# Paged rotary attention with output projection, per-sequence mixing and low-rank weights

A Trainium2 kernel in raw Bass, and a series of changes to it. Each change is traced through the code, then its result is given.

The kernel first projects sixteen tiles of tokens to keys, values and queries, then runs 128 attention steps, four to each of 32 sequences, in a software-pipelined Python loop. Each step computes scores on TensorE, adds a mask and takes a minimum on VectorE, exponentiates on ScalarE, transposes the probabilities and, on odd steps, multiplies them with the values; every pair of sequences then passes the output projection and the mixing and low-rank stages. Many fp32 operands are split into a high and a low part and multiplied in three combinations. SBUF is cut by hand into areas whose columns several views share, and GpSimd gathers cache rows and new rows into the ring `G` and new rows into the ring `N`. Each queue is sorted by a planned time, and data is ordered between engines only by the named waits, which `emit` turns into counts on one completion semaphore for each compute engine or on a transfer's own semaphore.

## The inputs

The reference program's inputs, by name, type and shape:

~~~text
x: float32 [32, 64, 512]
itok_Bx257_0_4111: int32 [32, 257]
itok_B_37_3939: int32 [32]
itok_B_0_7: int32 [32]
itok_B_0_3: int32 [32]
itok_B_0_6: int32 [32]
L0_cond_Wq: float32 [512, 512]
L0_cond_Wk: float32 [256, 512]
L0_cond_Wv: float32 [256, 512]
L0_cond_Wo: float32 [512, 512]
L0_cond_q_norm_scale: float32 [64]
L0_cond_k_norm_scale: float32 [64]
L0_cond_k_blocks: float32 [4112, 4, 16, 64]
L0_cond_v_blocks: float32 [4112, 4, 16, 64]
L1_cond_weights: float32 [8, 64, 64]
L2_cond_W_base: float32 [512, 512]
L2_cond_Wt: float32 [512, 512]
L2_cond_A: float32 [4, 16, 512]
L2_cond_B_w: float32 [4, 512, 16]
L2_cond_Wp: float32 [512, 512]
L2_cond_scaling: float32 [4]
L3_cond_W: float32 [512, 512]
L3_cond_A: float32 [8, 16, 512]
L3_cond_Bm: float32 [8, 512, 16]
L3_cond_scalings: float32 [8]
~~~

## The kernel

This version passes the check below. Parts that the changes do not touch are left out, as marked.

~~~python
import concourse.bass as bass
from concourse import mybir
from contextlib import ExitStack
def paged_attention_mix_lora(nc, A):
    f32, fr = mybir.dt.float32, mybir.dt.float32r
    i32, u32 = mybir.dt.int32, mybir.dt.uint32
    ALU = mybir.AluOpType
    ACT = mybir.ActivationFunctionType
    AX = mybir.AxisListType
    NSEQ, NPAIR = 32, 16
    ROW = 516
    NROWS = 4112 * 16
    NSTEP = 128
    NB, NT = 5, 3
    BIG = 1e30
    EPS = 1e-6
    MAGIC = 12582912.0
    TWO_PI = (6.28125, 0.0019350051879882812, 3.0199159819e-07)
    COMBOS = ((0, 0), (0, 1), (1, 0))
    ctx = ExitStack()
    with ctx:
        SIZE, SIZE_R = 30096, 18432
        M = ctx.enter_context(nc.sbuf_tensor("M", [128, SIZE], f32))
        MR = ctx.enter_context(nc.sbuf_tensor("MR", [128, SIZE_R], fr))
        bank = [ctx.enter_context(nc.psum_tensor(f"bank{i}", [128, 512], f32)) for i in range(8)]
        kn_d = nc.dram_tensor("kn_d", [2048, ROW], f32, kind="Internal").ap()
        ix_d = nc.dram_tensor("ix_d", [2, 32, 320], f32, kind="Internal").ap()
        g2_d = nc.dram_tensor("g2_d", [64, 512], f32, kind="Internal").ap()
        g3_d = nc.dram_tensor("g3_d", [128, 512], f32, kind="Internal").ap()
        e_d = nc.dram_tensor("e_d", [32, 128, 128], f32, kind="Internal").ap()
        class Area:
            def __init__(self, t, start, size):
                self.t, self.at, self.end = t, start, start + size
            def take(self, n):
                a, self.at = self.at, self.at + n
                assert self.at <= self.end, (self.at, self.end)
                return self.t[:, a:a + n]
        top, top_r = Area(M, 0, SIZE), Area(MR, 0, SIZE_R)
        def area(n, whole=top, views=2):
            a = whole.at
            whole.take(n)
            return [Area(whole.t, a, n) for _ in range(views)]
        qn_a, qn_b = area(8192)
        cst_a, _ = area(2892)
        g_a, g_b = area(NB * 1032 + NT * 516)
        x_a, x_b = area(1152)
        t_a, t_b, t_c = area(5136, views=3)
        s_a, s_b = area(768)
        p_a, p_b, p_c = area(5248, views=3)
        c_a, c_b = area(4096, top_r)
        wo_a, wo_b = area(4096, top_r)
        r_a, r_b = area(4096 + 4096 + 2048, top_r)
        def v3(ap, a):
            return ap.rearrange("p (a b) -> p a b", a=a)
        def v4(ap, a, b):
            return ap.rearrange("p (a b c) -> p a b c", a=a, b=b)
        qn = v3(qn_a.take(8192), 16)
        Chl = [v3(c_a.take(2048), 4) for _ in range(2)]
        WOhl = [v3(wo_a.take(2048), 4) for _ in range(2)]
        cst = cst_a.take(556)
        ident, ub = cst[:, 0:128], cst[:, 128:512]
        inv, tcol, sgn = cst[:, 512:544], cst[:, 544:545], cst[:, 548:552]
        blk = cst[0:64, 552:556]
        cs = cst_a.take(1024).rearrange("p (c j f) -> p c j f", c=2, j=16)
        sclA, sclB = cst_a.take(128), cst_a.take(128)
        idxC = v3(cst_a.take(64).bitcast(u32), 2)
        idxW = v3(cst_a.take(64).bitcast(u32), 2)
        idxN = cst_a.take(32).bitcast(u32)
        thr = cst_a.take(32)
        seq = cst_a.take(96).bitcast(i32)
        ii = cst_a.take(56).bitcast(i32)
        sc23, eps = cst_a.take(2), cst_a.take(1)
        bm = cst_a.take(4)
        ones = cst_a.take(128)
        RQ = v3(cst_a.take(128), 16)
        SSQ = v3(cst_a.take(128), 16)
        nq = [v3(cst_a.take(64), 8) for _ in range(5)]
        G = [v3(g_b.take(1032), 2) for _ in range(NB)]
        N = [g_b.take(516) for _ in range(NT)]
        ES = M[:, g_b.at - 4096:g_b.at].rearrange("p (c k r) -> p c k r", c=32, k=4)
        TE = g_a.take(1024).rearrange("p (o e b) -> p o e b", o=16, e=2)
        TI = v3(g_a.take(96), 3)
        offt = v3(g_a.take(512), 16)
        v0, v4 = v3(g_a.take(512), 16), v3(g_a.take(512), 16)
        XA, XB = v3(g_a.take(192), 2), v3(g_a.take(192), 2)
        Xt = v3(g_a.take(176), 2)
        eq = v3(g_a.take(960), 6)
        junk = [g_a.take(96) for _ in range(6)]
        Wb = g_a.take(160)
        D5 = v3(g_a.take(160), 5)
        offx = v3(g_a.take(96), 6)
        t1, t2 = v3(g_a.take(96), 6), v3(g_a.take(96), 6)
        R = g_a.take(6).bitcast(i32)
        W5 = g_a.take(6).bitcast(i32)
        Rf, W5f, wint = g_a.take(6), g_a.take(6), g_a.take(6)
        s4, ridx = g_a.take(1).bitcast(i32), g_a.take(2).bitcast(u32)
        an = g_a.take(4).bitcast(i32)
        bit, nbit = g_a.take(4), g_a.take(4)
        krm, kvm = g_a.take(32).bitcast(i32), g_a.take(32)
        posf = g_a.take(16)
        wz = g_a.take(80)
        Y32 = v3(eq.rearrange("p a b -> p (a b)")[:, 0:640], 2)
        WKVhl = [v3(r_a.take(2048), 4) for _ in range(2)]
        WQhl = [v3(r_a.take(2048), 4) for _ in range(2)]
        NX = 6
        xhl = [[v3(ar.take(512), 4) for _ in range(2)] for ar in (r_a, r_a, wo_b, wo_b, wo_b, wo_b)]
        xraw = [v3(x_a.take(512), 4) for _ in range(2)]
        kk = [t_a.take(256) for _ in range(2)]
        ta, tb = [t_a.take(256) for _ in range(2)], [t_a.take(256) for _ in range(2)]
        sm, sqk, sqq = t_a.take(256), t_a.take(256), t_a.take(512)
        t_a.take(512)
        NROW = 4
        rows = [t_a.take(516) for _ in range(NROW)]
        tabk = [v3(s_a.take(128), 2) for _ in range(2)]
        small = [[s_a.take(4) for _ in range(7)] for _ in range(2)]
        t_c.take(512)
        ang = t_c.take(512)
        U, K = v3(t_c.take(1024), 2), v3(t_c.take(1024), 2)
        p_c.take(2304)
        first = [p_c.take(512) for _ in range(4)]
        wtR, wptR, w3R, wbR = (v3(qn_b.take(2048), 4) for _ in range(4))
        split = [[c_b.take(512) for _ in range(4)] for _ in range(2)]
        a2t, b2t = v3(p_a.take(256), 4), v3(p_a.take(256), 4)
        a3t, g3 = v3(p_a.take(512), 4), p_a.take(512)
        F2T, G2T = p_a.take(512), v3(p_a.take(256), 4)
        Hb, F2s = v3(p_a.take(512), 4), p_a.take(256)
# ... lines 127 to 130 left out
        def ring(ar, n, size, f=lambda ap: ap):
            return [f(ar.take(size)) for _ in range(n)]
        KT = ring(r_b, 2, 1280, lambda ap: ap.rearrange("p (g s) -> p g s", g=4))
        oT = ring(r_b, 2, 1024, lambda ap: ap.rearrange("p (h c t) -> p h c t", h=2, c=4))
        qT = ring(r_b, 2, 1536, lambda ap: ap.rearrange("p (h b c t) -> p h b c t", h=3, b=2, c=4))
        x2T = [v3(r_b.take(512), 4) for _ in range(2)]
        Es = ring(r_b, 2, 512, lambda ap: ap.rearrange("p (h s k r) -> p h s k r", h=2, s=2, k=4))
        PTs = ring(t_b, 2, 640)
        P = t_b.take(1280)
        rec, mn, _ = t_b.take(8), t_b.take(8), t_b.take(240)
        osb = ring(t_b, 2, 256)
        Sm = ring(t_b, 3, 320)
# ... lines 143 to 145 left out
        BD = ring(s_b, 2, 128)
        BDI = ring(s_b, 2, 128)
# ... lines 148 to 153 left out
        sem = {n: ctx.enter_context(nc.semaphore("done_" + n)) for n in ("T", "A", "V", "G")}
        queue = {n: [] for n in ("T", "A", "V", "G", "S")}
        place = {n: {} for n in ("T", "A", "V", "G", "S")}
        now = [0.0]
        def job(eng, name, waits, fn, at=None):
            queue[eng].append((now[0] if at is None else at, name, waits, fn))
        class Transfers:
            def __init__(self, name):
                self.sem, self.n = ctx.enter_context(nc.semaphore(name)), 0
            def go(self, eng, waits, fn, at=None):
                self.n += 16
                queue[eng].append((now[0] if at is None else at, None, waits, lambda e, s=self.sem: fn(e).then_inc(s, 16)))
                return (self, self.n)
        def in_order():
            for eng, jobs in queue.items():
                jobs.sort(key=lambda j: j[0])
                for _, name, _, _ in jobs:
                    if name is not None:
                        assert name not in place[eng], name
                        place[eng][name] = len(place[eng]) + 1
        def emit(eng, e):
            seen = {}
            for _, name, waits, fn in queue[eng]:
                for w in waits:
                    s, n = (w[0].sem, w[1]) if isinstance(w[0], Transfers) else (sem[w[0]], place[w[0]][w[1]])
                    if seen.get(id(s), (0,))[0] < n:
                        seen[id(s)] = (n, s)
                        e.wait_ge(s, n)
                ins = fn(e)
                if name is not None:
                    ins.then_inc(sem[eng], 1)
        def load(name, dst, src, waits=(), at=None):
            return Transfers(name).go("S", list(waits), lambda e: e.dma_start(dst, src), at)
        def copy(dst, src):
            return lambda e: e.activation(dst, src, ACT.Copy)
        def sub(dst, a, b):
            return lambda e: e.tensor_tensor(dst, a, b.bitcast(f32), ALU.subtract)
        def tt(dst, a, b, op):
            return lambda e: e.tensor_tensor(dst, a, b, op)
        def ts(dst, a, s1, s2, op0, op1=None):
            if op1 is None:
                return lambda e: e.tensor_scalar(dst, a, s1, None, op0)
            return lambda e: e.tensor_scalar(dst, a, s1, s2, op0, op1)
        def stt(dst, a, s, b, op0, op1):
            return lambda e: e.scalar_tensor_tensor(out=dst, in0=a, scalar=s, in1=b, op0=op0, op1=op1)
        def mm(e, out, l, r, start, stop):
            return e.matmul(out, l, r, start=start, stop=stop)
# ... lines 201 to 222 left out
        def load_x(j):
            ld_x[j] = xld[j % 2].go("S", [("V", ("xl", j - 2))] if j >= 2 else [("G", "ones")],
                                    lambda e: e.dma_start(xraw[j % 2], A["xT"][j]), (-18.1, -15, -5)[j] if j < 3 else plan[f"KV{j}"] - 14)
        for k in range(4):
            d = load(f"ld_wkv{k}", first[k], A["wkv"][:, k, :], at=-18 + 0.1 * k)
            job("A", ("wkvh", k), [d], copy(WKVhl[0][:, k, :], first[k]), 8.3 + 0.7 * k)
            job("GGVV"[k], ("wkvl", k), [("A", ("wkvh", k))], sub(WKVhl[1][:, k, :], first[k], WKVhl[0][:, k, :]), 8.5 + 0.9 * k)
        for k in range(4):
            d = load(f"ld_wq{k}", first[k], A["wq"][:, k, :], [("GGVV"[k], ("wkvl", k))], -4)
            job("A", ("wqh", k), [d], copy(WQhl[0][:, k, :], first[k]), (17.1, 17.15, 20, 20)[k])
            job("GGVV"[k], ("wql", k), [("A", ("wqh", k))], sub(WQhl[1][:, k, :], first[k], WQhl[0][:, k, :]),
                (17.3, 18.5, 20.6, 20.6)[k])
        kvc, cR, pw = ii[:, 0:1], ii[:, 1:3], ii[:, 3:7]
        kvrow, kvp = ii[:, 7:39], ii[:, 39:55]
        def iota(name, dst, pattern, base):
            job("G", name, [], lambda e: e.iota(dst, pattern, base=base, channel_multiplier=0,
                                                allow_small_or_imprecise_dtypes=True))
# ... lines 240 to 254 left out
        job("V", "posf", [ld_inv], ts(posf, kvp, tcol, None, ALU.add), 3.2)
        job("V", "bit", [("V", "an")], ts(bit, an, 1.0, None, ALU.min))
        job("V", "kvm", [("V", "krm")], lambda e: e.tensor_copy(kvm, krm))
        job("V", "nbit", [("V", "bit")], ts(nbit, bit, -1.0, 1.0, ALU.mult, ALU.add))
# ... lines 259 to 278 left out
        job("V", "TE4", [], tt(TE[:, :, 1, :], TE[:, :, 1, :], v4, ALU.mult), 18)
        job("V", "r5", [("V", "r4")], ts(U, U, 3.1415925, -3.1415925, ALU.min, ALU.max), 12.3)
        job("A", "sin", [("V", "r5")], lambda e: e.activation(cs.rearrange("p c j f -> p c (j f)"), U, ACT.Sin), 13.6)
        now[0] = 14.1
# ... lines 283 to 301 left out
        def greatest(name, n, a, b, out):
            job("V", (name, n), [("V", ("eq", 5)), ("V", "TE4")] + ([greatest.free[n % 6]] if n % 6 in greatest.free else []),
                lambda e: e.tensor_tensor_reduce(junk[n % 6][:, 0:a.shape[1]], a, b, 1.0, 0.0, ALU.mult, ALU.max, out))
            greatest.free[n % 6] = ("V", (name, n))
# ... lines 306 to 336 left out
        def f2t(h):
            def fn(e):
                for k in (2 * h, 2 * h + 1):
                    i = mm(e, bank[7][0:64, :], a2t[:, k, :], wtR[:, k, :], k == 0, k == 3)
                return i
            return fn
        def g2t(e):
            for p in range(4):
                for k in range(4):
                    i = mm(e, bank[6][:, 64 * p:64 * p + 64], wptR[:, k, 128 * p:128 * p + 128], b2t[:, k, :],
                           k == 0, k == 3)
            return i
# ... lines 349 to 367 left out
            def cmul(e, k=k, sp=sp):
                for c in range(4):
                    for n, (a, b) in enumerate(COMBOS):
                        i = mm(e, bank[2 + c][:, :], sp[a][:, 128 * c:128 * c + 128], sp[2 + b],
                               k == 0 and n == 0, k == 3 and n == 2)
                return i
            job("T", ("C", k), [("G", ("P3l", k)), ("V", "Wb")], cmul, plan[f"C{k}"])
        now[0] = plan["C3"] + 2.7
        for c in range(4):
            job("A", ("Ch", c), [("T", ("C", 3))], copy(Chl[0][:, c, :], bank[2 + c][:, :]))
            job("V", ("Cl", c), [("A", ("Ch", c))], sub(Chl[1][:, c, :], bank[2 + c][:, :], Chl[0][:, c, :]))
        def f3t(e):
            for k in range(4):
                i = mm(e, bank[7][:, :], a3t[:, k, :], wbR[:, k, :], k == 0, k == 3)
            return i
        def hmul(e):
            for p in range(4):
                i = mm(e, bank[6][0:64, 256:384], G2T[:, p, :], a3t[:, p, :], p == 0, p == 3)
            return i
        def g2mul(e):
            for p in range(4):
                i = mm(e, bank[7][0:64, :], G2T[:, p, :], w3R[:, p, :], p == 0, p == 3)
            return i
        def f2tr(e):
            for k in range(4):
                i = e.transpose(bank[6][:, 64 * k:64 * k + 64], F2T[0:64, 128 * k:128 * k + 128], ident[0:64, 0:64])
            return i
# ... lines 395 to 410 left out
        for k in range(4):
            def emul(e, k=k):
                mm(e, bank[2 + k][:, :], F3T[:, 128 * k:128 * k + 128],
                   ident.unsqueeze(1).to_broadcast([128, 4, 128]), True, False)
                return mm(e, bank[2 + k][:, :], F2T[0:64, 128 * k:128 * k + 128],
                          Hb[0:64].rearrange("p a b -> p (a b)"), False, True)
            job("T", ("E", k), [("A", "F3T"), ("V", "Hb"), ("V", ("Cl", k))], emul, plan[f"E{k}"])
            now[0] = plan[f"E{k}"] + 1.8
# ... lines 419 to 433 left out
        def split_x(j):
            s = xhl[j % NX]
            t = (8.2, 11.7, 16.5)[j] if j < 3 else plan[f"KV{j}"] - 5
            free = [("T", ("Q", j - NX))] if j >= NX else []
            job("A", ("xh", j), [ld_x[j]] + free, copy(s[0], xraw[j % 2]), t)
            job("V", ("xl", j), [("A", ("xh", j))], sub(s[1], xraw[j % 2], s[0]), t + 0.6)
        def proj(j, W, b):
            def fn(e):
                s = xhl[j % NX]
                for k in range(4):
                    for n, (p, q) in enumerate(COMBOS):
                        i = mm(e, bank[b][:, :], s[p][:, k, :], W[q][:, k, :], k == 0 and n == 0, k == 3 and n == 2)
                return i
            return fn
        def table(dst, j, a, sc, c):
            return tt(dst.rearrange("p (h f) -> p h f", h=2), sc[:, a],
                      cs[:, c, j, :].unsqueeze(1).to_broadcast([128, 2, 32]), ALU.mult)
        def newton(pre, n, t, u, ss, vv, rt, r0, na, nb, rr, scale, waits, free):
            job("A", (pre + "rt", n), waits + free + [("G", "eps")], lambda e: e.activation(rt, ss, ACT.Sqrt, bias=eps, scale=1.0 / 64), t + 0.7)
            job("V", (pre + "vv", n), waits + free, ts(vv, ss, 1.0 / 64, EPS, ALU.mult, ALU.add), u)
            job("V", (pre + "r0", n), [("A", (pre + "rt", n))], lambda e: e.reciprocal(r0, rt), u + 0.7)
            job("V", (pre + "na", n), [("V", (pre + "r0", n))], tt(na, r0, r0, ALU.mult), u + 0.8)
            job("V", (pre + "nb", n), [("V", (pre + "na", n))], stt(nb, vv, -0.5 * scale, na, ALU.mult, ALU.mult), u + 1)
            job("V", (pre + "rr", n), [("V", (pre + "nb", n))], stt(rr, nb, 1.5 * scale, r0, ALU.add, ALU.mult), u + 1.2)
# ... lines 458 to 476 left out
            def bc(n):
                return tabk[s2][:, n].unsqueeze(1).to_broadcast([128, 4, 64])
# ... lines 479 to 490 left out
        def tile_q(j):
            t = plan[f"Q{j}"]
            b = 0 if j in (11, 13, 15) else 1
            free = [("A", ("evv", 15) if j == 11 else ("evq", j - 2 if j > 11 else j - 1))] if j else []
            job("T", ("Q", j), [("G", ("wql", 1)), ("V", ("wql", 3))] + free, proj(j, WQhl, b), t)
            job("A", ("evq", j), [("T", ("Q", j))] + ([("T", "G2"), ("G", ("P3l", 3))] if j >= 8 else [("T", "G2T")]), copy(qn[:, j, :], bank[b][:, :]), t + 2.7)
            job("A", ("sqq", j), [("A", ("evq", j))] + ([("V", ("ssq", j - 1))] if j else []),
                lambda e: e.activation(sqq, qn[:, j, :], ACT.Square), t + 2.7)
            job("V", ("ssq", j), [("A", ("sqq", j))],
                lambda e: e.tensor_reduce(SSQ[:, j, :], v3(sqq, 8), AX.X, ALU.add), t + 3.8)
        def norm_q(h):
            t = plan[f"Q{8 * h + 7}"] + 4.5
            half = slice(8 * h, 8 * h + 8)
            newton("q", h, t, 1012 if h else t, SSQ[:, half], *nq, RQ[:, half], -0.0625, [("V", ("ssq", 8 * h + 7))], [("V", ("qrr", 0))] if h else [])
        def rope_q(j, t, early=None, steps=(1, 1, 2.5, 2.5)):
            free = [("V", ("q1", j - 1))] if j else pre_end
# ... lines 507 to 509 left out
            def bc(n):
                return tabq[:, n].unsqueeze(1).to_broadcast([128, 8, 64])
# ... lines 512 to 526 left out
        EARLY = 3
        for j in range(EARLY):
            rope_q(j, (plan["Q12"], 1005, 1011)[j], plan["KV15"] + 12 if j == 1 else None)
        def turn(e):
            b = bank[7]
            for n in range(4):
                w, c = n // 2, n % 2
                e.transpose(b[:, 32 * n:32 * n + 32], Y32[0:32, w, 128 * c:128 * c + 128], ident[0:32, 0:32])
            for h in range(2):
                i = mm(e, b[64 * h:64 * h + 64, 128:160], Y32[0:32, 1, 256:320], ident[0:32, 0:32], True, True)
            return i
# ... lines 538 to 542 left out
        kn_all = [kn_done[j] for j in range(16 - NROW, 16)]
        gs = [Transfers(f"gather{i}") for i in range(NB)]
        tsem = [Transfers(f"tail{i}") for i in range(NT)]
        cached, patched, tailed = {}, {}, {}
        def gather_cache(b):
            for c in range(2):
                cached[b] = gs[b % NB].go("G", ([("V", "idxN"), ("T", "turn")] if b < 2 else [e_done] + [("V", ("wol", 3))] * (b == NB - 1)) + ([("T", ("PV", 2 * (b - NB) + 1))] if b >= NB else []),
                                          lambda e, c=c: e.indirect_dma_start(
                    G[b % NB][:, c, :], None, A["cache"], bass.IndirectOffsetOnAxis(ap=idxC[:, c, b:b + 1], axis=0),
                    bounds_check=NROWS - 1, oob_is_err=False))
        def gather_new(b):
            for c in range(2):
                patched[b] = gs[b % NB].go("G", [cached[b], *kn_all],
                                           lambda e, c=c: e.indirect_dma_start(
                    G[b % NB][:, c, :], None, kn_d, bass.IndirectOffsetOnAxis(ap=idxW[:, c, b:b + 1], axis=0),
                    bounds_check=2047, oob_is_err=False))
        def gather_tail(b, at=None):
            n = N[b % NT]
            tailed[b] = tsem[b % NT].go("G", [e_done, *kn_all] + ([("T", ("PV", 2 * (b - NT) + 1))] if b >= NT else []),
                                        lambda e: e.indirect_dma_start(
                n, None, kn_d, bass.IndirectOffsetOnAxis(ap=idxN[:, b:b + 1], axis=0),
                bounds_check=2047, oob_is_err=False))
        def zero_tail(b, at=None):
            v = N[b % NT][:, 256:516].rearrange("p (c e d) -> p c e d", c=2, e=2)
            job("V", ("zero0", b), [tailed[b]], lambda e: e.memset(v[0:64, :, 1, :], 0.0), at)
            job("V", ("zero", b), [], lambda e: e.memset(v[64:128, :, 0, :], 0.0), at)
        for b in range(NB):
            now[0] = (plan["turn"] + 2, plan["turn"] + 6, plan["KV15"] + 5.5, 1000, 1026)[b]
            gather_cache(b)
        for k in range(4):
            buf = (stage + [G[NB - 1][:, n, 0:512] for n in range(2)])[k]
            d = load(f"ld_wo{k}", buf, A["wo"][:, k, :], [e_done], plan["KV15"] + 10)
            job("A", ("woh", k), [d, ("T", ("Q", 15))], copy(WOhl[0][:, k, :], buf), 1016 + 2.5 * k)
            job("V", ("wol", k), [("A", ("woh", k))], sub(WOhl[1][:, k, :], buf, WOhl[0][:, k, :]), 1017 + 2.5 * k)
        now[0] = plan["KV15"] + 9.5
        end1 = [("V", ("rmk", 15)), *kn_all]
        for n in range(2):
            job("G", ("bd0", n), end1, lambda e, n=n: e.memset(BD[n], 0.0), plan["KV15"] + 11)
        for n in range(2):
            job("G", ("z0", n), [], lambda e, n=n: e.memset(zT[n], 0.0), plan["KV15"] + 11)
        w1ld = [Transfers(f"w1ld{i}") for i in range(2)]
# ... lines 584 to 588 left out
        def value(e, n, hi):
            return e.value_load(seq[0:1, n:n + 1], min_val=0, max_val=hi)
# ... lines 591 to 596 left out
                def w1(e, b=b, h=h):
                    r = value(e, b, 7)
                    return e.dma_start(BD[s][64 * h:64 * h + 64, 64 * h:64 * h + 64],
                                       A["w1"][bass.ds(r, 1), :, :].rearrange("o c d -> (o c) d"))
# ... lines 601 to 603 left out
                def ge(e, b=b, h=h):
                    r2, r3 = value(e, 32 + b, 3), value(e, 64 + b, 7)
                    return e.dma_start(Er[s][:, 128 * h:128 * h + 128],
                                       e_d[bass.ds(r2 * 8 + r3, 1), :, :].rearrange("o p x -> (o p) x"))
                e_in[j] = eld[s].go("S", [("G", ("El", j - 2))] if j >= 2 else [e_done], ge)
                def g2(e, b=b, h=h):
                    r2 = value(e, 32 + b, 3)
                    return e.dma_start(Gs[s][32 * h:32 * h + 16, :],
                                       g2_d[bass.ds(r2 * 16, 16), :])
                def g3l(e, b=b, h=h):
                    r3 = value(e, 64 + b, 7)
                    return e.dma_start(Gs[s][32 * h + 16:32 * h + 32, :],
                                       g3_d[bass.ds(r3 * 16, 16), :])
                gld[s].go("S", [("T", ("x4", j - 2))] if j >= 2 else [], g2)
                g_in[j] = gld[s].go("S", [], g3l)
        def add_eye(j):
            s = j % 2
            job("G", ("BDI", j), [w1_in[j]] + ([("T", ("L1", j - 2))] if j >= 2 else []),
                tt(BDI[s], BD[s], ident, ALU.add))
            er = Er[s].rearrange("p (s k r) -> p s k r", s=2, k=4)
            job("A", ("Eh", j), [e_in[j]] + ([("T", ("z", j - 2))] if j >= 2 else [("T", ("Q", 15))]), copy(Es[s][:, 0], er))
            job("G", ("El", j), [("A", ("Eh", j))], sub(Es[s][:, 1], er, Es[s][:, 0]))
        def mask(b, at=None):
            job("G", ("mask", b), [("V", ("min", 4 * (b - 3) + 3))] if b >= 3 else [("V", ("xl", 15))],
                ts(Mb[b % 3], ub, thr[:, b:b + 1], BIG, ALU.is_lt, ALU.mult), at)
        def keysT(b, gp, at=None):
            sl = b % NB
            n = 2 * b + gp
            o = bank[5 if n == 1 else 4]
            def fn(e):
                c0 = 128 * gp
                for c in range(2):
                    e.transpose(o[:, 64 + 128 * c:192 + 128 * c], G[sl][:, c, c0:c0 + 128], ident)
                for c in (0, 320):
                    i = e.transpose(o[:, c:c + 64], N[b % NT][0:64, c0:c0 + 128], ident[0:64, 0:64])
                return i
            free = [("A", ("Ee", 2)), ("A", ("Ee", 3))][n:n + 1] or [
                ("V", ("qTl1", n // 4)) if n >= 4 and n % 4 == 0 else ("V", ("KTl1", n - 1))]
            job("T", ("KT", n), [patched[b], tailed[b]] + free, fn, at)
            for h in range(2):
                k, s = KT[b % 2][:, 2 * gp + h, :], o[64 * h:64 * h + 64, 64 - 64 * h:384 - 64 * h]
                hi, lo = k[64 * h:64 * h + 64], k[64 - 64 * h:128 - 64 * h]
                job("A", (f"KTh{h}", n), [("T", ("KT", n))] + ([("T", ("S", 4 * b - 5))] if b >= 2 else []),
                    copy(hi, s), at and at + 0.6)
                job("V", (f"KTl{h}", n), [("A", (f"KTh{h}", n))], sub(lo, s, hi), at and at + 1)
        def queriesT(j, before, at=None):
            o = bank[4 if j else 7]
            def fn(e):
                for c in range(4):
                    i = e.transpose(o[:, 128 * c:128 * c + 128], qn[:, j, 128 * c:128 * c + 128], ident)
                return i
            job("T", ("qT", j), [("V", ("rmq", j))] + before, fn, at)
            src = o[:, :].rearrange("p (c b t) -> p b c t", c=4, b=2)
            free = [("T", ("S", 8 * j - 9))] if j >= 2 else []
            for n in range(2):
                r, x = slice(64 * n, 64 * n + 64), slice(64 - 64 * n, 128 - 64 * n)
                q = qT[j % 2]
                job("A", (f"qTh{n}", j), [("T", ("qT", j))] + free, copy(q[r, n], src[r]), at and at + 0.05)
                job("A", (f"qTx{n}", j), [], copy(q[x, n], src[r]), at and at + 0.06)
                job("V", (f"qTl{n}", j), [("A", (f"qTx{n}", j))], sub(q[r, 2], src[r], q[r, n]), at and at + 0.1)
        def scores(i):
            b, g = i // 4, i % 4
            j, gp, h = b // 2, g // 2, g % 2
            r = slice(64 * h, 64 * h + 64)
            odd = 64 - 64 * h
            def fn(e):
                q = [qT[j % 2][:, x, b % 2, 2 * gp:2 * gp + 2, :].rearrange("p c t -> p (c t)") for x in (h, 2)]
                k = KT[b % 2][:, g, :]
                mm(e, bank[i % 2][:, 0:320], q[0], k, True, False)
                return mm(e, bank[i % 2][:, 0:320], q[1][r], k[r], False, True)
            job("T", ("S", i), [("V", ("KTl1", 2 * b + gp)), ("V", ("qTl1", j)), ("A", ("qTx1", j))] +
                ([("V", ("min", i - 2))] if i >= 2 else [("A", ("evq", 15)), ("A", ("evv", 15))]), fn)
            job("V", ("min", i), [("T", ("S", i)), ("G", ("mask", b))] + [("A", ("exp", i - 3)) if i >= 3 else ("V", ("ssq", 15))],
                lambda e: e.tensor_tensor_reduce(Sm[i % 3], bank[i % 2][:, 0:320], Mb[b % 3][:, odd:odd + 320], 1.0, 3e38,
                                                 ALU.add, ALU.min, mn[:, i % 8:i % 8 + 1]))
        def softmax(i):
            s = 320 * (i % 4)
            job("A", ("exp", i), [("V", ("min", i))] + ([("T", ("PT", i - 4 | 1))] if i >= 4 else [("T", ("Q", 15))]),
                lambda e: e.activation(P[:, s:s + 320], Sm[i % 3], ACT.Exp, bias=mn[:, i % 8:i % 8 + 1], scale=-1.0))
        def probsT(i):
            h, u = i % 2, i // 2
            s = 640 * (u % 2)
            o = bank[2 + h]
            n = 384 if h else 256
            def fn(e):
                for c, x in enumerate((384, 512, 256) if h else (0, 128)):
                    m = e.transpose(o[:, 128 * c:128 * c + 128], P[:, s + x:s + x + 128], ident)
                return m
            job("T", ("PT", i), [("A", ("exp", i))] + ([("A", ("PTe", i - 2))] if i >= 2 else [("A", ("Ee", 1))]), fn)
            job("A", ("PTe", i), [("T", ("PT", i))] + ([("T", ("PV", u - 2))] if u >= 2 else []),
                copy(PTs[u % 2][:, 256 * h:256 * h + n], o[:, 0:n]))
        def values(u):
            b, gp = u // 2, u % 2
            sl = b % NB
            def fn(e):
                p, c0 = PTs[u % 2], 256 + 130 * gp
                o = bank[5][:, 130 * gp:130 * gp + 130]
                mm(e, o, p[:, 512:640], N[b % NT][:, c0:c0 + 130], True, False)
                for h in range(2):
                    for c in range(2):
                        m = mm(e, o[:, 65 * h:65 * h + 65], p[:, 256 * h + 128 * c:256 * h + 128 * c + 128],
                               G[sl][:, c, c0 + 65 * h:c0 + 65 * h + 65], False, h + c == 2)
                return m
            job("T", ("PV", u), [("A", ("PTe", 2 * u + 1)), ("V", ("zero", b))] + ([("V", ("on", b - 1))] if b else [("V", ("KTl1", 1))]), fn)
        def normed(b):
            o = bank[5][:, 0:260].rearrange("p (g d) -> p g d", g=4)
            rc = rec[:, 4 * (b % 2):4 * (b % 2) + 4]
            job("V", ("rec", b), [("T", ("PV", 2 * b + 1))] + ([("V", ("on", b - 2))] if b >= 2 else [("V", ("qrr", 1))]), lambda e: e.reciprocal(rc, o[:, :, 64]))
            job("V", ("on", b), [("V", ("rec", b))] + ([("T", ("oT", b - 2))] if b >= 2 else []),
                tt(v3(osb[b % 2], 4), o[:, :, 0:64], rc.unsqueeze(2).to_broadcast([128, 4, 64]), ALU.mult))
        def headsT(b, before):
            j = b // 2
            def fn(e):
                for p in range(2):
                    i = e.transpose(bank[7][:, 128 * p:128 * p + 128], osb[b % 2][:, 128 * p:128 * p + 128], ident)
                return i
            job("T", ("oT", b), [("V", ("on", b))] + before, fn)
            src = bank[7][:, 0:256].rearrange("p (c t) -> p c t", c=4)
            h, l = (oT[j % 2][:, n, :, 64 * (b % 2):64 * (b % 2) + 64] for n in range(2))
            job("A", ("oTh", b), [("T", ("oT", b))] + ([("T", ("Wo", j - 2))] if j >= 2 else []), copy(h, src))
            job("V", ("oTl", b), [("A", ("oTh", b))], sub(l, src, h))
        def outproj(j, part):
            def fn(e):
                for k in (0, 1) if part == 0 else (2, 3):
                    for n, (x, y) in enumerate(COMBOS):
                        i = mm(e, bank[6][:, :], oT[j % 2][:, x, k, :], WOhl[y][:, k, :],
                               k == 0 and n == 0, k == 3 and n == 2)
                return i
            name = ("Woa", j) if part == 0 else ("Wo", j)
            waits = [("V", ("oTl", 2 * j + 1)), ("V", ("wol", 3))] + ([("A", ("out", j - 1))] if j else [("V", "Hb"), ("A", "F2s")])
            job("T", name, waits if part == 0 else [], fn)
            if part:
                job("V", ("x1", j), [("T", ("Wo", j)), xn_in[j]] + ([("T", ("L1", j - 1))] if j else []),
                    tt(x1, bank[6][:, :], xn[j % 2], ALU.add))
        def mixtok(j, before):
            def fn(e):
                for c in range(4):
                    i = mm(e, bank[7][:, 128 * c:128 * c + 128], x1[:, 128 * c:128 * c + 128], BDI[j % 2], True, True)
                return i
            job("T", ("L1", j), [("V", ("x1", j)), ("G", ("BDI", j))] + before, fn)
            src = v3(bank[7][:, :], 4)
            job("A", ("x2h", j), [("T", ("L1", j))] + ([("T", ("x4b", j - 1))] if j else []), copy(x2T[0], src))
            job("V", ("x2l", j), [("A", ("x2h", j))], sub(x2T[1], src, x2T[0]))
        def lowrank(j):
            s = j % 2
            def fn(e):
                for h in range(2):
                    for k in range(4):
                        for n, (x, y) in enumerate(COMBOS):
                            i = mm(e, bank[7][0:32, 64 * h:64 + 64 * h], Es[s][:, x, h, k, :],
                                   x2T[y][:, k, 64 * h:64 * h + 64], k == 0 and n == 0, k == 3 and n == 2)
                return i
            job("T", ("z", j), [("V", ("x2l", j)), ("G", ("El", j))], fn)
            for h in range(2):
                job("A", (f"zc{h}", j), [("T", ("z", j)), ("G", ("z0", 1))] + ([("T", ("x4", j - 2))] if j >= 2 else []),
                    copy(zT[s][32 * h:32 * h + 32, 64 * h:64 * h + 64], bank[7][0:32, 64 * h:64 * h + 64]))
        def final(j, part):
            s = j % 2
            def fn(e):
                if part < 2:
                    for k in (0, 1) if part == 0 else (2, 3):
                        for n, (x, y) in enumerate(COMBOS):
                            i = mm(e, bank[6][:, :], x2T[x][:, k, :], Chl[y][:, k, :], k == 0 and n == 0, False)
                else:
                    i = mm(e, bank[6][:, :], zT[s][0:64, :], Gs[s][0:64, :], False, True)
                return i
            name = (("x4a", j), ("x4b", j), ("x4", j))[part]
            waits = ([("V", ("x2l", j)), ("V", ("Cl", 3))], [], [("A", ("zc1", j)), g_in[j]])[part]
            job("T", name, waits, fn)
            if part == 2:
                job("A", ("out", j), [("T", ("x4", j))] + ([out_of[j - 2]] if j >= 2 else [("V", ("wol", 3))]),
# ... lines 775 to 777 left out
        for b in range(3):
            mask(b, plan["KV15"] + 1 + 2 * b)
        now[0] = plan["KV15"] + 10
        gather_new(0)
        gather_tail(0)
        gather_new(1)
        now[0] = 1000
        gather_tail(1)
        gather_new(2)
        gather_tail(2)
        gather_new(3)
        for b in range(3):
            zero_tail(b, (1001, 1003, 1013)[b])
        now[0] = 1027
        gather_new(4)
        now[0] = 1000
        load_pair(0)
        load_pair(1)
        keysT(0, 0, plan["KT0"])
        keysT(0, 1, plan["KT1"])
        queriesT(0, [("V", "idxN")], plan["end"])
        keysT(1, 0, 1006)
        keysT(1, 1, 1008)
        for i in range(-2, NSTEP + 14):
            now[0] = 1010 + 2.5 * i
            b, g = i // 4, i % 4
            j, k = i // 8, i % 8
            if g == 0 and 1 <= b <= NSEQ:
                normed(b - 1)
            if i + 2 < NSTEP:
                scores(i + 2)
            if 0 <= i + 1 < NSTEP:
                probsT(i + 1)
            if i + 2 < NSTEP:
                softmax(i + 2)
            if i >= 0:
                jp = j - 1
                if k == 1 and 0 <= jp < NPAIR:
                    headsT(2 * jp + 1, [("V", ("oTl", 2 * jp))])
                if g == 0 and 1 <= b and b + 1 < NSEQ:
                    keysT(b + 1, 0)
                if g == 1 and 1 <= b and b + 1 < NSEQ:
                    keysT(b + 1, 1)
                if k == 0 and 0 <= jp - 1 < NPAIR:
                    final(jp - 1, 2)
                    if jp + 1 < NPAIR:
                        load_pair(jp + 1)
                if k == 1 and 0 <= jp < NPAIR:
                    add_eye(jp)
                if k == 2 and 0 <= jp < NPAIR:
                    outproj(jp, 0)
                if k == 2 and j + 1 < NPAIR:
                    queriesT(j + 1, [("V", ("KTl1", 4 * j + 3))])
                if k == 3 and 0 <= jp < NPAIR:
                    outproj(jp, 1)
                if k == 4 and 0 <= jp < NPAIR:
                    mixtok(jp, [("V", ("oTl", 2 * jp + 1))])
                if k == 5 and 0 <= jp < NPAIR:
                    lowrank(jp)
# ... lines 837 to 839 left out
                    final(jp, 1)
                if k == 7 and j < NPAIR:
                    headsT(2 * j, [("A", ("zc1", jp))] if jp >= 0 else [("V", ("qTl1", 0))])
                if k == 6 and j + EARLY < NPAIR:
                    rope_q(j + EARLY, now[0], None, (0.5, 1, 3, 10.5))
                if g == 0 and b < NSEQ:
                    if b >= 1 and b + 2 < NSEQ:
                        mask(b + 2)
                    if 1 <= b and b + NB - 1 < NSEQ:
                        gather_cache(b + NB - 1)
                    if 2 <= b and b + NB - 2 < NSEQ:
                        gather_new(b + NB - 2)
                if 1 <= b and b + 2 < NSEQ:
                    if g == 0:
                        gather_tail(b + 2)
                    if g == 3:
                        zero_tail(b + 2)
            if 0 <= i < NSTEP and g % 2:
                values(i // 2)
        closing = [(t, t.n) for t in (bounce, tabw, *knw, *outs)]
        in_order()
        with nc.Block() as block:
            @block.sync
            def _(e):
                emit("S", e)
                for t, n in closing:
                    e.wait_ge(t.sem, n)
            @block.tensor
            def _(e):
                emit("T", e)
            @block.scalar
            def _(e):
                emit("A", e)
            @block.vector
            def _(e):
                emit("V", e)
            @block.gpsimd
            def _(e):
                emit("G", e)
    return place, queue
_INV = [0x3f800000, 0x3f3ff911, 0x3f0ff59a, 0x3ed7e89b, 0x3ea1e89b, 0x3e72d423, 0x3e361887, 0x3e088d77,
# ... lines 881 to 883 left out
def _constants(np):
    c = np.zeros((128, 556), np.float32)
    c[:, 0:128] = np.eye(128)
    t, u = np.arange(128)[:, None] % 64, np.arange(-64, 320)[None, :] % 320
    c[:, 128:512] = np.where((u > t) & (u <= t + 256), u, -1e9)
    c[:, 512:544] = np.array(_INV, np.uint32).view(np.float32)
    c[:, 544] = np.arange(128) % 64
    c[:, 548:552] = [1, -1, 1, -1]
    c[:64, 552:556] = np.arange(64)[:, None] // 16 == np.arange(4)[None, :]
    p = np.arange(128)
    r = np.stack([(p % 32) * 276 + 5 * (p // 32), (p % 32) * 276 + 16], 1)
    return c, r
def _layout(np, x, tables, lens, subj, a2, a3, p):
    def rows(w):
        return np.ascontiguousarray(w.reshape(4, 128, -1).transpose(1, 0, 2))
    def heads(w):
        return w.reshape(2, 2, 2, 64, 512).transpose(0, 2, 1, 3, 4).reshape(512, 512)
    c, r = _constants(np)
    i32 = np.int32
    ii = np.concatenate([np.tile(lens, 4)[:, None], np.broadcast_to(r, (128, 2)), np.tile([[8, 4, 2, 1]], (128, 1)),
                         np.tile(lens[None, :], (128, 1)), np.repeat(lens.reshape(16, 2).T, 64, axis=0),
# ... lines 905 to 926 left out
def kernel(x, itok_Bx257_0_4111, itok_B_37_3939, itok_B_0_7, itok_B_0_3, itok_B_0_6, **rest):
# ... lines 928 to 934 left out
    arrays = _layout(np, np.asarray(x), np.asarray(itok_Bx257_0_4111), np.asarray(itok_B_37_3939),
                     np.asarray(itok_B_0_7), np.asarray(itok_B_0_3), np.asarray(itok_B_0_6), p)
    nc = bacc.Bacc("TRN2", target_bir_lowering=False, num_devices=1)
    aps = {}
    for n, a in arrays.items():
        aps[n] = nc.dram_tensor("in_" + n, a.shape, mybir.dt.from_np(a.dtype), kind="ExternalInput").ap()
    aps["out"] = nc.dram_tensor("out", (2048, 512), mybir.dt.float32, kind="ExternalOutput").ap()
# ... lines 942 to 945 left out
~~~

## The check

Each version is built for the chip and then run in the instruction-level simulator with its race detector on. The run must end, and the outputs must be finite and agree with the reference within bounds. A version can fail by a data race (a PSUM bank conflict among them), a semaphore race, a deadlock, NaN or inf, wrong values, a read of memory that it has not written, or a refusal by the build. The simulator fills memory that was never written with NaN and refuses most reads of bytes that still belong to an earlier tile.

## Change 1, to the kernel above

~~~diff
--- before.py
+++ after.py
@@ -19,7 +19,7 @@
     COMBOS = ((0, 0), (0, 1), (1, 0))
     ctx = ExitStack()
     with ctx:
-        SIZE, SIZE_R = 30096, 18432
+        SIZE, SIZE_R = 29964, 18432
         M = ctx.enter_context(nc.sbuf_tensor("M", [128, SIZE], f32))
         MR = ctx.enter_context(nc.sbuf_tensor("MR", [128, SIZE_R], fr))
         bank = [ctx.enter_context(nc.psum_tensor(f"bank{i}", [128, 512], f32)) for i in range(8)]
@@ -41,7 +41,7 @@
             whole.take(n)
             return [Area(whole.t, a, n) for _ in range(views)]
         qn_a, qn_b = area(8192)
-        cst_a, _ = area(2892)
+        cst_a, _ = area(2760)
         g_a, g_b = area(NB * 1032 + NT * 516)
         x_a, x_b = area(1152)
         t_a, t_b, t_c = area(5136, views=3)
@@ -74,7 +74,6 @@
         ones = cst_a.take(128)
         RQ = v3(cst_a.take(128), 16)
         SSQ = v3(cst_a.take(128), 16)
-        nq = [v3(cst_a.take(64), 8) for _ in range(5)]
         G = [v3(g_b.take(1032), 2) for _ in range(NB)]
         N = [g_b.take(516) for _ in range(NT)]
         ES = M[:, g_b.at - 4096:g_b.at].rearrange("p (c k r) -> p c k r", c=32, k=4)
@@ -108,7 +107,8 @@
         kk = [t_a.take(256) for _ in range(2)]
         ta, tb = [t_a.take(256) for _ in range(2)], [t_a.take(256) for _ in range(2)]
         sm, sqk, sqq = t_a.take(256), t_a.take(256), t_a.take(512)
-        t_a.take(512)
+        nq = [v3(t_a.take(64), 8) for _ in range(5)]
+        t_a.take(192)
         NROW = 4
         rows = [t_a.take(516) for _ in range(NROW)]
         tabk = [v3(s_a.take(128), 2) for _ in range(2)]
@@ -660,7 +660,7 @@
                 q = qT[j % 2]
                 job("A", (f"qTh{n}", j), [("T", ("qT", j))] + free, copy(q[r, n], src[r]), at and at + 0.05)
                 job("A", (f"qTx{n}", j), [], copy(q[x, n], src[r]), at and at + 0.06)
-                job("V", (f"qTl{n}", j), [("A", (f"qTx{n}", j))], sub(q[r, 2], src[r], q[r, n]), at and at + 0.1)
+                job("V", (f"qTl{n}", j), [("A", (f"qTh{n}", j))], sub(q[r, 2], src[r], q[r, n]), at and at + 0.1)
         def scores(i):
             b, g = i // 4, i % 4
             j, gp, h = b // 2, g // 2, g % 2
@@ -702,7 +702,7 @@
                 for h in range(2):
                     for c in range(2):
                         m = mm(e, o[:, 65 * h:65 * h + 65], p[:, 256 * h + 128 * c:256 * h + 128 * c + 128],
-                               G[sl][:, c, c0 + 65 * h:c0 + 65 * h + 65], False, h + c == 2)
+                               G[sl][:, c, c0 + 65 * h:c0 + 65 * h + 65], False, c == 1)
                 return m
             job("T", ("PV", u), [("A", ("PTe", 2 * u + 1)), ("V", ("zero", b))] + ([("V", ("on", b - 1))] if b else [("V", ("KTl1", 1))]), fn)
         def normed(b):
~~~

The change moves `nq` from `cst_a` to `t_a`, shrinks that area and `M`, makes `qTl` wait on `qTh` instead of `qTx`, and sets the PV stop flag at `c == 1`. Two things are to be checked: whether `bank[4]` is rewritten only after `qTx` has read it, and whether no `t_b` buffer sharing `nq`'s columns is live while `norm_q(1)` uses them.

For `j >= 1`, `queriesT` fills `bank[4]`, and ScalarE runs `qTh0`, `qTx0`, `qTh1`, `qTx1`. `keysT` with `n % 4 == 0` rewrites the bank after `("V", ("qTl1", n // 4))`. That job now waits on `qTh1` alone, so `qTx1` may still be reading the same partitions while VectorE reads them: a first fault. The rewrite itself stays ordered: `PT` 8j-3 stands before it on TensorE and waits for `exp` 8j-3, which ScalarE runs after `qTx1`.

`nq[0]` takes columns 2560 to 2623 of `t_a`, where `t_b` keeps `mn` at 2568 to 2575. `min` 0 to 2 sort at 1005, 1007.5 and 1010, and `norm_q(1)` overwrites them at 1012 with no wait for `min` 2: a second fault.

`queriesT(0, ...)` uses `bank[7]`. Its offsets 0.05 and 0.06 sort ScalarE as `qTh0`, `qTh1`, `qTx0`, `qTx1`. `qTl0` waits on the first, while `qTx0`, two places later, reads the same partitions 0 to 63. The Trainium skill's page "PSUM — Partial Sum Buffer" counts two engines reading one bank and quadrant together as a collision with corrupt reads. `min` 0 waits for `S` 0, which waits for `qTl1` 0, so this collision is met before the other two faults.

Verdict: it fails with a data race.

Result: the version failed with a data race.

~~~text
PsumBankConflict: PSUM bank conflict (core 0): DVE READ(bank7) and the earlier Activation READ(bank7) both use PSUM bank 7, partitions 0-31, and nothing orders them: the earlier instruction is Activation instruction #151 and engine DVE is only synchronized with Activation instructions through #149. Two engines may not access one 2048-byte PSUM bank within the same 32-partition quadrant at the same time, reads included and whether or not their bytes overlap (here partitions 0-63 on Activation and 0-63 on DVE): the bank is one single-ported RAM per partition and the hardware does not arbitrate. On trn2 the NEFF runs to completion and NRT reports TRAINIUM_NC_ERROR_TYPE_PSUM_COLLISION (NRT_EXEC_COMPLETED_WITH_ERR, code 1004), a colliding read can return corrupted data and a colliding Activation or DVE write is mostly dropped; measured for every pairing of a PE write, an Activation read or write and a DVE read or write in one block, clean across quadrants and across banks. Order the two with a semaphore wait, or put them on different banks. (neuron-cc's scheduler fences such pairs, in a pass concourse does not run; Tile serializes the accesses to each PSUM bank.)
[cut]
~~~

## Change 2, to the kernel above

~~~diff
--- before.py
+++ after.py
@@ -19,7 +19,7 @@
     COMBOS = ((0, 0), (0, 1), (1, 0))
     ctx = ExitStack()
     with ctx:
-        SIZE, SIZE_R = 30096, 18432
+        SIZE, SIZE_R = 29964, 18432
         M = ctx.enter_context(nc.sbuf_tensor("M", [128, SIZE], f32))
         MR = ctx.enter_context(nc.sbuf_tensor("MR", [128, SIZE_R], fr))
         bank = [ctx.enter_context(nc.psum_tensor(f"bank{i}", [128, 512], f32)) for i in range(8)]
@@ -41,7 +41,7 @@
             whole.take(n)
             return [Area(whole.t, a, n) for _ in range(views)]
         qn_a, qn_b = area(8192)
-        cst_a, _ = area(2892)
+        cst_a, _ = area(2760)
         g_a, g_b = area(NB * 1032 + NT * 516)
         x_a, x_b = area(1152)
         t_a, t_b, t_c = area(5136, views=3)
@@ -74,7 +74,6 @@
         ones = cst_a.take(128)
         RQ = v3(cst_a.take(128), 16)
         SSQ = v3(cst_a.take(128), 16)
-        nq = [v3(cst_a.take(64), 8) for _ in range(5)]
         G = [v3(g_b.take(1032), 2) for _ in range(NB)]
         N = [g_b.take(516) for _ in range(NT)]
         ES = M[:, g_b.at - 4096:g_b.at].rearrange("p (c k r) -> p c k r", c=32, k=4)
@@ -108,7 +107,8 @@
         kk = [t_a.take(256) for _ in range(2)]
         ta, tb = [t_a.take(256) for _ in range(2)], [t_a.take(256) for _ in range(2)]
         sm, sqk, sqq = t_a.take(256), t_a.take(256), t_a.take(512)
-        t_a.take(512)
+        nq = [v3(t_a.take(64), 8) for _ in range(5)]
+        t_a.take(192)
         NROW = 4
         rows = [t_a.take(516) for _ in range(NROW)]
         tabk = [v3(s_a.take(128), 2) for _ in range(2)]
@@ -702,7 +702,7 @@
                 for h in range(2):
                     for c in range(2):
                         m = mm(e, o[:, 65 * h:65 * h + 65], p[:, 256 * h + 128 * c:256 * h + 128 * c + 128],
-                               G[sl][:, c, c0 + 65 * h:c0 + 65 * h + 65], False, h + c == 2)
+                               G[sl][:, c, c0 + 65 * h:c0 + 65 * h + 65], False, c == 1)
                 return m
             job("T", ("PV", u), [("A", ("PTe", 2 * u + 1)), ("V", ("zero", b))] + ([("V", ("on", b - 1))] if b else [("V", ("KTl1", 1))]), fn)
         def normed(b):
~~~

The change takes the five `nq` tiles from `t_a` instead of `cst_a`, shrinks that area and `M` by 132 columns, and sets the stop flag in `values` at `c == 1`. Two things are to be checked: whether `rec`, `mn` and `osb` are untouched between the first write and last read of `nq`, and whether both 65-column halves in `bank[5]` still accumulate fully.

The tiles before `nq` in `t_a` take 2560 columns, so `vv`, which is `nq[0]`, lies at 2560 to 2623 and `nb` at 2816 to 2879. In `t_b`, `PTs` and `P` also take 2560: `rec` lies at 2560, `mn` at 2568 to 2575, `osb` from 2816. `rec` 0 waits on `("V", ("qrr", 1))` and `on` 0 follows it, so `rec` and `osb` come after `nq`. Apart from `S` and `mask`, `min` 0 to 2 wait only on `("V", ("ssq", 15))`, and they sort at 1005, 1007.5 and 1010. `qvv` 1 sorts at 1012 and waits on `ssq` 15 and `qrr` 0, both before `min` 2. VectorE thus writes column 2570 twice with no wait between, and `exp` 2, which waits only for `min` 2 and `Q` 15, can take `vv` as its bias.

In `values` the first matmul starts all 130 columns, and four more add to two halves of 65. The Trainium skill's page "PSUM — Partial Sum Buffer" gives `last_mm` no effect on hardware, so on the chip an earlier stop loses nothing. The overwritten `mn` is a fault.

Verdict: it fails with a data race.

Result: the version failed with a data race.

~~~text
RaceCondition: Single-core race (core 0)
WRITE(M) without proper synchronization with prior op WRITE(M) which is DVE instruction #497, but this WRITE is only synchronized with DVE instructions through #494.
Prior Instruction I-7742 : DVE TENSOR_TENSOR_REDUCE_ADD_MIN wait:S[done_T]>=58 out=[dt.float32@M_set+22780:[[29964, 128], [1, 320]], dt.float32@M_set+21382:[[29964, 128], [1, 1]]] in=[dt.float32@bank0_set:[[512, 128], [1, 320]], dt.float32@M_set+17724:[[29964, 128], [1, 320]], 300000000000000000000000000000000000000, 1] isa_opcode=174 verify=True op_name=TENSOR_TENSOR_REDUCE_ADD_MIN rd1_en=True subdim=0 shape=CustomDveShape.TTSS imm2=0.0 row=2 perf_max=0 stateful=False 
[cut]
~~~

## Change 3, to the kernel above

~~~diff
--- before.py
+++ after.py
@@ -11,15 +11,18 @@
     ROW = 516
     NROWS = 4112 * 16
     NSTEP = 128
-    NB, NT = 5, 3
+    NB, NT = 5, 4
     BIG = 1e30
     EPS = 1e-6
     MAGIC = 12582912.0
     TWO_PI = (6.28125, 0.0019350051879882812, 3.0199159819e-07)
     COMBOS = ((0, 0), (0, 1), (1, 0))
+    PER_PAIR = {"S": 8, "min": 8, "exp": 8, "PT": 8, "PTe": 8, "PV": 4, "KT": 4, "KTh0": 4, "KTh1": 4, "KTl0": 4, "KTl1": 4,
+                "rec": 2, "on": 2, "oT": 2, "oTh": 2, "oTl": 2, "mask": 2, "zero0": 2, "zero1": 2}
+    SHIFT = {}
     ctx = ExitStack()
     with ctx:
-        SIZE, SIZE_R = 30096, 18432
+        SIZE, SIZE_R = 30612, 18432
         M = ctx.enter_context(nc.sbuf_tensor("M", [128, SIZE], f32))
         MR = ctx.enter_context(nc.sbuf_tensor("MR", [128, SIZE_R], fr))
         bank = [ctx.enter_context(nc.psum_tensor(f"bank{i}", [128, 512], f32)) for i in range(8)]
~~~

The change raises `NT` from 3 to 4, enlarges `M` by 516 columns, and adds the tables `PER_PAIR` and `SHIFT`. Two things are to be checked: whether `N[3]` and the shifted `ES` share columns of the `g` area with nothing live at the same time, and whether the `PV` wait in `gather_tail` covers the last reader of each slot in the four-slot ring.

Five `G` tiles of 1032 and four `N` tiles of 516 make an area of 7224 columns, so `N[3]` lies at 6708 to 7223; `SIZE` grows by exactly 516, and `M` with `MR` takes 196,176 bytes per partition of about 208 KiB. The printed `g_a` tiles end at 5565. `ES`, the last 4096 columns, starts at 3128 instead of 2612: it frees `v4`, `XA`, `XB` and `G[2]`, and from `Xt` on covers, besides `N[3]`, only tiles it covered already, whose jobs and waits, those of `N` apart, the diff does not touch. Above 5565 only `N` shares its columns, and each `gather_tail` waits on `e_done`, the wait that also gates the first reads of `e_d`.

`gather_tail(b)` now waits on `PV` 2(b-4)+1 from b = 4. The former tenant b-4 is read by two `KT` and two `PV` jobs, all on TensorE, and that one is the last in program order. Its `zero` precedes it through `("V", ("zero", b))`. `keysT`, `values`, `zero_tail` and `tsem` all index by `NT`, so the four slots and their semaphores match.

Verdict: it passes the check.

Result: the version passed the check.

## Change 4, to the kernel above

~~~diff
--- before.py
+++ after.py
@@ -41,7 +41,7 @@
             whole.take(n)
             return [Area(whole.t, a, n) for _ in range(views)]
         qn_a, qn_b = area(8192)
-        cst_a, _ = area(2892)
+        cst_a, _ = area(2760)
         g_a, g_b = area(NB * 1032 + NT * 516)
         x_a, x_b = area(1152)
         t_a, t_b, t_c = area(5136, views=3)
@@ -74,7 +74,6 @@
         ones = cst_a.take(128)
         RQ = v3(cst_a.take(128), 16)
         SSQ = v3(cst_a.take(128), 16)
-        nq = [v3(cst_a.take(64), 8) for _ in range(5)]
         G = [v3(g_b.take(1032), 2) for _ in range(NB)]
         N = [g_b.take(516) for _ in range(NT)]
         ES = M[:, g_b.at - 4096:g_b.at].rearrange("p (c k r) -> p c k r", c=32, k=4)
@@ -108,7 +107,8 @@
         kk = [t_a.take(256) for _ in range(2)]
         ta, tb = [t_a.take(256) for _ in range(2)], [t_a.take(256) for _ in range(2)]
         sm, sqk, sqq = t_a.take(256), t_a.take(256), t_a.take(512)
-        t_a.take(512)
+        nq = [v3(t_a.take(64), 8) for _ in range(5)]
+        t_a.take(192)
         NROW = 4
         rows = [t_a.take(516) for _ in range(NROW)]
         tabk = [v3(s_a.take(128), 2) for _ in range(2)]
@@ -702,7 +702,7 @@
                 for h in range(2):
                     for c in range(2):
                         m = mm(e, o[:, 65 * h:65 * h + 65], p[:, 256 * h + 128 * c:256 * h + 128 * c + 128],
-                               G[sl][:, c, c0 + 65 * h:c0 + 65 * h + 65], False, h + c == 2)
+                               G[sl][:, c, c0 + 65 * h:c0 + 65 * h + 65], False, c == 1)
                 return m
             job("T", ("PV", u), [("A", ("PTe", 2 * u + 1)), ("V", ("zero", b))] + ([("V", ("on", b - 1))] if b else [("V", ("KTl1", 1))]), fn)
         def normed(b):
~~~

The change takes the five `nq` tiles from `t_a` instead of `cst_a`, shrinks the `cst_a` area while `SIZE` stays, and sets the stop flag in `values` at `c == 1`. Two things are to be checked: whether the remaining `cst_a` tiles fit in 2760 columns, and whether `norm_q(1)` and the jobs writing `mn`, `rec` and `osb` use the shared columns at separate times.

The remaining `cst_a` tiles take 556 and 1024 columns, 256 for `sclA` and `sclB`, 160 for the three index tiles, 32 for `thr`, 96 for `seq`, 56 for `ii`, 7 for `sc23`, `eps` and `bm`, and 384 for `ones`, `RQ` and `SSQ`. That is 2571 of 2760. The areas of `M` sum to 29964 of 30096, so the asserts hold.

`newton` receives `nq[0]` as `vv`, at columns 2560 to 2623 of the `t` area; `mn` lies there at 2568 to 2575. `rec` 0 waits for `qrr` 1, and `osb` is written after `rec`, so those two are separate. `min` 2 writes column 2570 at 1010. `qvv` 1 follows on VectorE at 1012, writes all 64 columns, and waits only for `ssq` 15 and `qrr` 0, both earlier. The Trainium skill's page "VectorE: DVE Perf Modes" says the drain between two operations is no visibility fence, so nothing orders these writes. `exp` 2 still needs that minimum as its bias, and the lifetimes overlap.

Verdict: it fails with a data race.

Result: the version failed with a data race.

~~~text
RaceCondition: Single-core race (core 0)
WRITE(M) without proper synchronization with prior op WRITE(M) which is DVE instruction #497, but this WRITE is only synchronized with DVE instructions through #494.
Prior Instruction I-7742 : DVE TENSOR_TENSOR_REDUCE_ADD_MIN wait:S[done_T]>=58 out=[dt.float32@M_set+22780:[[30096, 128], [1, 320]], dt.float32@M_set+21382:[[30096, 128], [1, 1]]] in=[dt.float32@bank0_set:[[512, 128], [1, 320]], dt.float32@M_set+17724:[[30096, 128], [1, 320]], 300000000000000000000000000000000000000, 1] isa_opcode=174 verify=True op_name=TENSOR_TENSOR_REDUCE_ADD_MIN rd1_en=True subdim=0 shape=CustomDveShape.TTSS imm2=0.0 row=2 perf_max=0 stateful=False 
[cut]
~~~
